# Start-up of the first embedding tile: split loads, redistribution of the first rounding copies between Scalar and Vector, fewer warm-up matmuls

A Trainium2 kernel in raw Bass, reviewed for correctness before it was run.

## The reference

~~~python
import numpy as np
import jax
import jax.numpy as jnp
def _softmax(x, axis=-1):
    return jax.nn.softmax(x, axis=axis)
def _gelu(x):
    return jax.nn.gelu(x, approximate=True)
def _silu(x):
    return jax.nn.silu(x)
def _sigmoid(x):
    return jax.nn.sigmoid(x)
def _layernorm(x, axis=-1, eps=1e-05):
    m = jnp.mean(x, axis=axis, keepdims=True)
    v = jnp.var(x, axis=axis, keepdims=True)
    return (x - m) / jnp.sqrt(v + eps)
def _scatter_add(tgt, idx, src, axis=0):
    return tgt.at[idx].add(src)
def _segment_sum(src, seg, n):
    return jax.ops.segment_sum(src, seg, n)
kernel_name = 'mk_rec_standalone_d1_rec_r8_d3ff70'
def setup_inputs(seed: int=0):
    np.random.seed(seed)
    _w = jnp.asarray
    def _rec_inputs():
        import jax
        import jax.numpy as jnp
        _rk = jax.random.key(seed)
        r_sae_features = jax.random.uniform(jax.random.fold_in(_rk, 1), (1024, 2048), jnp.float32, 0.0, 1)
        return r_sae_features
    r_sae_features = _rec_inputs()
    def _L0_rec_setup():
        import jax, jax.numpy as jnp
        import numpy as np
        B, N, D, O = (1024, 2048, 512, 512)
        key = jax.random.key(seed)
        ks = jax.random.split(key, 8)
        s = lambda k, shape, scale: jax.random.normal(k, shape, dtype=jnp.float32) * scale
        return {'sae_features': jax.random.uniform(ks[0], (B, N), dtype=jnp.float32), 'emb': s(ks[1], (N, D), 0.02), 'linear_w': s(ks[2], (O, N), 0.01), 'linear_b': s(ks[3], (O,), 0.01), 'mlp1_w': s(ks[4], (D, D), 0.04), 'mlp1_b': s(ks[5], (D,), 0.01), 'mlp2_w': s(ks[6], (O, D), 0.04), 'mlp2_b': s(ks[7], (O,), 0.01)}
    _L0_rec_all = _L0_rec_setup()
    _L0_rec_in = {k: v for k, v in _L0_rec_all.items() if k in ('emb', 'linear_w', 'linear_b', 'mlp1_w', 'mlp1_b', 'mlp2_w', 'mlp2_b')}
    del _L0_rec_all
    return {'r_sae_features': r_sae_features, 'L0_rec_emb': _L0_rec_in['emb'], 'L0_rec_linear_w': _L0_rec_in['linear_w'], 'L0_rec_linear_b': _L0_rec_in['linear_b'], 'L0_rec_mlp1_w': _L0_rec_in['mlp1_w'], 'L0_rec_mlp1_b': _L0_rec_in['mlp1_b'], 'L0_rec_mlp2_w': _L0_rec_in['mlp2_w'], 'L0_rec_mlp2_b': _L0_rec_in['mlp2_b']}
def reference(r_sae_features, L0_rec_emb, L0_rec_linear_w, L0_rec_linear_b, L0_rec_mlp1_w, L0_rec_mlp1_b, L0_rec_mlp2_w, L0_rec_mlp2_b):
    import jax
    import jax.numpy as jnp
    def _L0_rec_ref(sae_features, emb, linear_w, linear_b, mlp1_w, mlp1_b, mlp2_w, mlp2_b):
        import jax, jax.numpy as jnp
        import numpy as np
        B, N, D, O = (1024, 2048, 512, 512)
        sum_emb = sae_features @ emb
        sum_sq = sae_features * sae_features @ (emb * emb)
        interaction = 0.5 * (sum_emb * sum_emb - sum_sq)
        h = jax.nn.relu(interaction @ mlp1_w.T + mlp1_b)
        interaction_out = h @ mlp2_w.T + mlp2_b
        linear_out = sae_features @ linear_w.T + linear_b
        return linear_out + interaction_out
    y = _L0_rec_ref(r_sae_features, L0_rec_emb, L0_rec_linear_w, L0_rec_linear_b, L0_rec_mlp1_w, L0_rec_mlp1_b, L0_rec_mlp2_w, L0_rec_mlp2_b)
    return y
_drawn_inputs = setup_inputs
def setup_inputs(seed=0):
    import zlib
    import numpy as np
    out = dict(_drawn_inputs(seed))
    spreads = {}
    factors = {}
    for name, (base, spread) in spreads.items():
        noise = np.random.default_rng([zlib.crc32(name.encode()), seed]).standard_normal(out[name].shape)
        drawn = base * np.exp(spread * noise) if base else spread * noise
        out[name] = jnp.asarray(drawn.astype(out[name].dtype))
    for name, factor in factors.items():
        out[name] = (out[name] * factor).astype(out[name].dtype)
    return out
~~~

## The kernel before

This version passed the check below.

~~~python
from contextlib import ExitStack
import concourse.bass as bass
from concourse import mybir
F32 = mybir.dt.float32
F32R = mybir.dt.float32r
ALU = mybir.AluOpType
ACT = mybir.ActivationFunctionType
P = 128
EMB, LIN, SQ = range(3)
def build(nc, xT, emb, linT, w1T, w2T, bias, outT):
    KT, _, B = xT.shape
    D = emb.shape[2]
    DT = D // P
    NB = 512
    H = B // NB
    BANKS = DT * H
    assert BANKS == 8 and H == 2 and KT % 2 == 0 and KT >= 16
    W1_AT, W2_AT, HID_AT, U_AT = 0, DT, 2 * DT, 2 * DT + BANKS
    RESULTS = [(j, 0, NB) for j in range(BANKS - 1)] + [(BANKS - 1, 0, NB // 2), (BANKS - 1, NB // 2, NB)]
    WARM_UPS = 9
    with ExitStack() as ctx:
        def sb(name, shape, dt=F32):
            return ctx.enter_context(nc.sbuf_tensor(name, shape, dt))
        def sem(name):
            return ctx.enter_context(nc.semaphore(name))
        mov_hi = sb("mov_hi", [P, H * KT, NB], F32R)
        mov_lo = sb("mov_lo", [P, H * KT, NB], F32R)
        sta_hi = sb("sta_hi", [P, 2, D], F32R)
        sta_lo = sb("sta_lo", [P, 2, D], F32R)
        mov_raw = sb("mov_raw", [P, 2, B])
        sta_raw = sb("sta_raw", [P, 2, D])
        mov_sq = sb("mov_sq", [P, 2, B])
        sta_sq = sb("sta_sq", [P, 2, D])
        w_raw = sb("w_raw", [P, DT, D])
        act = sb("act", [P, BANKS, NB])
        lin = sb("lin", [P, BANKS, NB])
        b_sb = sb("b_sb", [P, 3, DT])
        zeros = sb("zeros", [P, NB], mybir.dt.bfloat16)
        psum = ctx.enter_context(nc.psum_tensor("psum", [P, BANKS, NB], F32))
        sta_loaded = [sem(f"sta_loaded{i}") for i in range(2)]
        mov_loaded = [sem(f"mov_loaded{i}") for i in range(2)]
        w1_loaded = sem("w1_loaded")
        w2_loaded = sem("w2_loaded")
        b_loaded = sem("b_loaded")
        x00_loaded = sem("x00_loaded")
        x00_hi_ready = sem("x00_hi_ready")
        zeros_ready = sem("zeros_ready")
        sta_hi_ready = sem("sta_hi_ready")
        sta_lo_ready = sem("sta_lo_ready")
        tile_done = sem("tile_done")
        x_hi_ready = sem("x_hi_ready")
        x_lo_ready = sem("x_lo_ready")
        x2_ready = sem("x2_ready")
        x2_hi_ready = sem("x2_hi_ready")
        x2_lo_ready = sem("x2_lo_ready")
        e2_ready = sem("e2_ready")
        s_summed = sem("s_summed")
        s_evicted = sem("s_evicted")
        lin_summed = sem("lin_summed")
        lin_evicted = sem("lin_evicted")
        q_summed = sem("q_summed")
        u_ready = sem("u_ready")
        u_hi_ready = sem("u_hi_ready")
        u_lo_ready = sem("u_lo_ready")
        mlp1_summed = sem("mlp1_summed")
        hid_ready = sem("hid_ready")
        hid_hi_ready = sem("hid_hi_ready")
        hid_lo_ready = sem("hid_lo_ready")
        mlp2_summed = sem("mlp2_summed")
        y_ready = sem("y_ready")
        w1_hi_ready = sem("w1_hi_ready")
        w1_lo_ready = sem("w1_lo_ready")
        w2_hi_ready = sem("w2_hi_ready")
        w2_lo_ready = sem("w2_lo_ready")
        stored = sem("stored")
        def pair(ap, k):
            return ap[:, bass.ds(k * H, H), :]
        def loads(k, slot):
            return (k - slot) * 8 + 16
        block = ctx.enter_context(nc.Block())
        @block.sync
        def _(sp):
            def load_sta(src, k, slot, wait=None):
                if wait is not None:
                    sp.wait_ge(sta_lo_ready, wait)
                sp.dma_start(sta_raw[:, slot, :], src[bass.ds(k, 1), :, :].rearrange("a p n -> p (a n)")
                             ).then_inc(sta_loaded[slot], 16)
            def load_mov(k, slot, free=None, wait=None):
                if free is not None:
                    sp.wait_ge(free, wait)
                sp.dma_start(mov_raw[:, slot, :], xT[bass.ds(k, 1), :, :].rearrange("a p n -> p (a n)")
                             ).then_inc(mov_loaded[slot], 16)
            load_sta(emb, 0, 0)
            sp.dma_start(mov_raw[:, 0, NB:], xT[0, :, NB:]).then_inc(mov_loaded[0], 16)
            load_sta(emb, 1, 1)
            load_mov(1, 1)
            sp.dma_start(b_sb[:], bias).then_inc(b_loaded, 16)
            with sp.Fori(1, KT // 2) as pair_no:
                k0 = pair_no * 2
                for i in range(2):
                    load_sta(emb, k0 + i, i, k0 + i - 1)
                    load_mov(k0 + i, i, x_lo_ready, k0 + i - 1)
            with sp.Fori(0, KT // 2) as pair_no:
                k0 = pair_no * 2
                for i in range(2):
                    load_sta(linT, k0 + i, i, k0 + i + KT - 1)
            sp.dma_start(w_raw[:], w1T.rearrange("t p n -> p t n")).then_inc(w1_loaded, 16)
            for k in range(2):
                load_mov(k, k, x_lo_ready, KT + k - 1)
                load_sta(emb, k, k, 2 * KT + k - 1)
            with sp.Fori(1, KT // 2) as pair_no:
                k0 = pair_no * 2
                for i in range(2):
                    load_mov(k0 + i, i, x2_lo_ready, k0 + i - 1)
                    load_sta(emb, k0 + i, i, k0 + i + 2 * KT - 1)
            sp.wait_ge(w1_lo_ready, 1)
            sp.dma_start(w_raw[:], w2T.rearrange("t p n -> p t n")).then_inc(w2_loaded, 16)
            for n, (j, c0, c1) in enumerate(RESULTS):
                h, o = divmod(j, DT)
                sp.wait_ge(y_ready, n + 1)
                sp.dma_start(outT[o, :, h * NB + c0:h * NB + c1], lin[:, j, c0:c1]).then_inc(stored, 16)
            sp.wait_ge(stored, 16 * len(RESULTS))
        @block.tensor
        def _(pe):
            def product(bank, d, sta, slot, mov, at, start, stop):
                return nc.tensor.matmul(psum[:, bank, :], sta[:, slot, d * P:(d + 1) * P],
                                        mov[:, bass.ds(at, 1), :].rearrange("p a n -> p (a n)"),
                                        start=start, stop=stop)
            def use_tile(p, k, slot, mov_hi_sem, mov_lo_sem, first=False, last=False, evicted=None, summed=None):
                pe.wait_ge(sta_hi_ready, k + (p * KT + 1))
                pe.wait_ge(mov_hi_sem, k + 1)
                pe.wait_ge(mov_lo_sem, k + 1)
                pe.wait_ge(sta_lo_ready, k + (p * KT + 1))
                for d in range(DT):
                    if evicted is not None:
                        pe.wait_ge(evicted, H * (d + 1))
                    for h in range(H):
                        product(h * DT + d, d, sta_hi, slot, mov_hi, k * H + h, first, False)
                        product(h * DT + d, d, sta_hi, slot, mov_lo, k * H + h, False, False)
                    for h in range(H):
                        mm = product(h * DT + d, d, sta_lo, slot, mov_hi, k * H + h, False, last)
                        if h == H - 1 and d == DT - 1:
                            mm.then_inc(tile_done, 1)
                        if summed is not None and (h, d) != (H - 1, DT - 1):
                            mm.then_inc(summed, 1)
            pe.wait_ge(zeros_ready, 1)
            for _ in range(WARM_UPS):
                nc.tensor.matmul(psum[:, BANKS - 1, :], zeros[:, 0:P], zeros[:], start=True, stop=True)
            pe.wait_ge(sta_hi_ready, 1)
            for h in range(H):
                pe.wait_ge((x00_hi_ready, x_hi_ready)[h], 1)
                for d in range(DT):
                    product(h * DT + d, d, sta_hi, 0, mov_hi, h, True, False)
            pe.wait_ge(sta_lo_ready, 1)
            for d in range(DT):
                for h in range(H):
                    product(h * DT + d, d, sta_lo, 0, mov_hi, h, False, False)
            pe.wait_ge(x_lo_ready, 1)
            for d in range(DT):
                for h in range(H):
                    mm = product(h * DT + d, d, sta_hi, 0, mov_lo, h, False, False)
            mm.then_inc(tile_done, 1)
            use_tile(EMB, 1, 1, x_hi_ready, x_lo_ready)
            with pe.Fori(1, KT // 2 - 1) as pair_no:
                k0 = pair_no * 2
                for i in range(2):
                    use_tile(EMB, k0 + i, i, x_hi_ready, x_lo_ready)
            use_tile(EMB, KT - 2, 0, x_hi_ready, x_lo_ready)
            use_tile(EMB, KT - 1, 1, x_hi_ready, x_lo_ready, last=True, summed=s_summed)
            use_tile(LIN, 0, 0, x_hi_ready, x_lo_ready, first=True, evicted=s_evicted)
            use_tile(LIN, 1, 1, x_hi_ready, x_lo_ready)
            with pe.Fori(1, KT // 2 - 1) as pair_no:
                k0 = pair_no * 2
                for i in range(2):
                    use_tile(LIN, k0 + i, i, x_hi_ready, x_lo_ready)
            use_tile(LIN, KT - 2, 0, x_hi_ready, x_lo_ready)
            use_tile(LIN, KT - 1, 1, x_hi_ready, x_lo_ready, last=True, summed=lin_summed)
            use_tile(SQ, 0, 0, x2_hi_ready, x2_lo_ready, first=True, evicted=lin_evicted)
            use_tile(SQ, 1, 1, x2_hi_ready, x2_lo_ready)
            with pe.Fori(1, KT // 2 - 1) as pair_no:
                k0 = pair_no * 2
                for i in range(2):
                    use_tile(SQ, k0 + i, i, x2_hi_ready, x2_lo_ready)
            def use_for_bank(h, d, k):
                product(h * DT + d, d, sta_hi, k % 2, mov_hi, k * H + h, False, False)
                product(h * DT + d, d, sta_hi, k % 2, mov_lo, k * H + h, False, False)
                return product(h * DT + d, d, sta_lo, k % 2, mov_hi, k * H + h, False, k == KT - 1)
            for k in (KT - 2, KT - 1):
                pe.wait_ge(sta_hi_ready, SQ * KT + k + 1)
                pe.wait_ge(x2_hi_ready, k + 1)
                pe.wait_ge(x2_lo_ready, k + 1)
                pe.wait_ge(sta_lo_ready, SQ * KT + k + 1)
                for d in range(DT):
                    mm = use_for_bank(0, d, k)
                    if k == KT - 1:
                        mm.then_inc(q_summed, 1)
            for d in range(DT):
                use_for_bank(1, d, KT - 2)
                use_for_bank(1, d, KT - 1).then_inc(q_summed, 1)
            def mlp_bank(o, w_at, at, bank, c0, c1):
                for d in range(DT):
                    for n, (w, m) in enumerate(((mov_hi, mov_hi), (mov_hi, mov_lo), (mov_lo, mov_hi))):
                        mm = nc.tensor.matmul(psum[:, bass.ds(bank, 1), c0:c1].rearrange("p a n -> p (a n)"),
                                              w[:, w_at + d, o * P:(o + 1) * P],
                                              m[:, bass.ds(at + d, 1), c0:c1].rearrange("p a n -> p (a n)"),
                                              start=(d == 0 and n == 0), stop=(d == DT - 1 and n == 2))
                return mm
            pe.wait_ge(w1_hi_ready, 1)
            pe.wait_ge(w1_lo_ready, 1)
            with pe.Fori(0, H) as half:
                j0 = half * DT
                pe.wait_ge(u_hi_ready, j0 + DT)
                pe.wait_ge(u_lo_ready, j0 + DT)
                for o in range(DT):
                    mlp_bank(o, W1_AT, j0 + U_AT, j0 + o, 0, NB).then_inc(mlp1_summed, 1)
            pe.wait_ge(w2_hi_ready, 1)
            pe.wait_ge(w2_lo_ready, 1)
            for j, c0, c1 in RESULTS:
                h, o = divmod(j, DT)
                if (o, c0) == (0, 0):
                    pe.wait_ge(hid_hi_ready, (h + 1) * DT)
                    pe.wait_ge(hid_lo_ready, (h + 1) * DT)
                bank = j
                if c0 > 0:
                    bank = 0
                    pe.wait_ge(y_ready, 1)
                mlp_bank(o, W2_AT, HID_AT + h * DT, bank, c0, c1).then_inc(mlp2_summed, 1)
        @block.scalar
        def _(eng):
            def sta_leading(p, k, slot, wait=True):
                eng.wait_ge(sta_loaded[slot], loads(k, slot) + p * KT * 8)
                if wait:
                    eng.wait_ge(tile_done, k + (p * KT - 1))
                nc.scalar.copy(sta_hi[:, slot, :], sta_raw[:, slot, :]).then_inc(sta_hi_ready, 1)
            def squares(k, slot, reused=True):
                eng.wait_ge(mov_loaded[slot], loads(k, slot) + KT * 8)
                eng.wait_ge(tile_done, k + (KT + 1))
                if reused:
                    eng.wait_ge(x2_lo_ready, k - 1)
                nc.scalar.activation(mov_sq[:, slot, :], mov_raw[:, slot, :], ACT.Square).then_inc(x2_ready, 1)
                nc.scalar.activation(pair(mov_hi, k), mov_raw[:, slot, :].rearrange("p (h n) -> p h n", h=H),
                                     ACT.Square).then_inc(x2_hi_ready, 1)
                eng.wait_ge(sta_loaded[slot], loads(k, slot) + SQ * KT * 8)
                if reused:
                    eng.wait_ge(sta_lo_ready, k + (SQ * KT - 1))
                nc.scalar.activation(sta_sq[:, slot, :], sta_raw[:, slot, :], ACT.Square).then_inc(e2_ready, 1)
                eng.wait_ge(tile_done, k + (SQ * KT - 1))
                nc.scalar.activation(sta_hi[:, slot, :], sta_raw[:, slot, :], ACT.Square
                                     ).then_inc(sta_hi_ready, 1)
            eng.dma_start(mov_raw[:, 0, 0:NB], xT[0, :, 0:NB]).then_inc(x00_loaded, 16)
            eng.wait_ge(x00_loaded, 16)
            nc.scalar.copy(mov_hi[:, 0, :], mov_raw[:, 0, 0:NB]).then_inc(x00_hi_ready, 1)
            eng.wait_ge(sta_hi_ready, 1)
            sta_leading(EMB, 1, 1, wait=False)
            with eng.Fori(1, KT // 2) as pair_no:
                k0 = pair_no * 2
                for i in range(2):
                    sta_leading(EMB, k0 + i, i)
            sta_leading(LIN, 0, 0)
            for n in range(BANKS):
                d, h = divmod(n, H)
                if n < BANKS - 1:
                    eng.wait_ge(s_summed, n + 1)
                else:
                    eng.wait_ge(tile_done, KT)
                nc.scalar.activation(act[:, h * DT + d, :], psum[:, h * DT + d, :], ACT.Square
                                     ).then_inc(s_evicted, 1)
            sta_leading(LIN, 1, 1)
            with eng.Fori(1, KT // 2) as pair_no:
                k0 = pair_no * 2
                for i in range(2):
                    sta_leading(LIN, k0 + i, i)
            for k in range(2):
                squares(k, k, reused=False)
            with eng.Fori(1, KT // 2 - 1) as pair_no:
                k0 = pair_no * 2
                for i in range(2):
                    squares(k0 + i, i)
            eng.wait_ge(w1_loaded, 16)
            nc.scalar.copy(mov_hi[:, W1_AT:W1_AT + DT, :], w_raw[:]).then_inc(w1_hi_ready, 1)
            for k in (KT - 2, KT - 1):
                squares(k, k % 2)
            with eng.Fori(0, BANKS, 1) as j:
                eng.wait_ge(u_ready, j + 1)
                nc.scalar.copy(mov_hi[:, bass.ds(j + U_AT, 1), :], act[:, bass.ds(j, 1), :]).then_inc(u_hi_ready, 1)
            eng.wait_ge(w2_loaded, 16)
            nc.scalar.copy(mov_hi[:, W2_AT:W2_AT + DT, :], w_raw[:]).then_inc(w2_hi_ready, 1)
            eng.wait_ge(b_loaded, 16)
            with eng.Fori(0, H) as half:
                j0 = half * DT
                for o in range(DT):
                    eng.wait_ge(mlp1_summed, j0 + (o + 1))
                    nc.scalar.activation(act[:, bass.ds(j0 + o, 1), :], psum[:, bass.ds(j0 + o, 1), :], ACT.Relu,
                                         bias=b_sb[:, 1, o:o + 1], scale=0.5).then_inc(hid_ready, 1)
                    nc.scalar.activation(mov_hi[:, bass.ds(j0 + (HID_AT + o), 1), :],
                                         psum[:, bass.ds(j0 + o, 1), :], ACT.Relu,
                                         bias=b_sb[:, 1, o:o + 1], scale=0.5).then_inc(hid_hi_ready, 1)
        @block.vector
        def _(dve):
            def sta_rest(p, k, slot, src, wait=True):
                dve.wait_ge(sta_hi_ready, k + (p * KT + 1))
                if p == SQ:
                    dve.wait_ge(e2_ready, k + 1)
                if wait:
                    dve.wait_ge(tile_done, k + (p * KT - 1))
                nc.vector.tensor_tensor(sta_lo[:, slot, :], src[:, slot, :], sta_hi[:, slot, :].bitcast(F32),
                                        ALU.subtract).then_inc(sta_lo_ready, 1)
            def split_x(k, slot, wait=True):
                dve.wait_ge(mov_loaded[slot], loads(k, slot))
                raw = mov_raw[:, slot, :].rearrange("p (h n) -> p h n", h=H)
                nc.vector.tensor_copy(pair(mov_hi, k), raw).then_inc(x_hi_ready, 1)
                sta_rest(EMB, k, slot, sta_raw, wait)
                dve.wait_ge(x_hi_ready, k + 1)
                nc.vector.tensor_tensor(pair(mov_lo, k), raw, pair(mov_hi, k).bitcast(F32),
                                        ALU.subtract).then_inc(x_lo_ready, 1)
            def x2_rest(k, slot):
                dve.wait_ge(x2_ready, k + 1)
                dve.wait_ge(x2_hi_ready, k + 1)
                nc.vector.tensor_tensor(pair(mov_lo, k), mov_sq[:, slot, :].rearrange("p (h n) -> p h n", h=H),
                                        pair(mov_hi, k).bitcast(F32), ALU.subtract).then_inc(x2_lo_ready, 1)
            nc.vector.memset(zeros[:], 0.0).then_inc(zeros_ready, 1)
            dve.wait_ge(sta_loaded[0], 16)
            nc.vector.tensor_copy(sta_hi[:, 0, :], sta_raw[:, 0, :]).then_inc(sta_hi_ready, 1)
            dve.wait_ge(mov_loaded[0], 16)
            nc.vector.tensor_copy(mov_hi[:, 1, :], mov_raw[:, 0, NB:]).then_inc(x_hi_ready, 1)
            sta_rest(EMB, 0, 0, sta_raw, wait=False)
            dve.wait_ge(x00_hi_ready, 1)
            dve.wait_ge(x_hi_ready, 1)
            nc.vector.tensor_tensor(pair(mov_lo, 0), mov_raw[:, 0, :].rearrange("p (h n) -> p h n", h=H),
                                    pair(mov_hi, 0).bitcast(F32), ALU.subtract).then_inc(x_lo_ready, 1)
            split_x(1, 1, wait=False)
            with dve.Fori(1, KT // 2) as pair_no:
                k0 = pair_no * 2
                for i in range(2):
                    split_x(k0 + i, i)
            with dve.Fori(0, KT // 2) as pair_no:
                k0 = pair_no * 2
                for i in range(2):
                    sta_rest(LIN, k0 + i, i, sta_raw)
            x2_rest(0, 0)
            sta_rest(SQ, 0, 0, sta_sq)
            dve.wait_ge(b_loaded, 16)
            for n in range(BANKS):
                d, h = divmod(n, H)
                if n < BANKS - 1:
                    dve.wait_ge(lin_summed, n + 1)
                else:
                    dve.wait_ge(tile_done, 2 * KT)
                nc.vector.tensor_scalar(lin[:, h * DT + d, :], psum[:, h * DT + d, :], b_sb[:, 0, d:d + 1], None,
                                        ALU.add).then_inc(lin_evicted, 1)
            x2_rest(1, 1)
            sta_rest(SQ, 1, 1, sta_sq)
            with dve.Fori(1, KT // 2 - 1) as pair_no:
                k0 = pair_no * 2
                for i in range(2):
                    x2_rest(k0 + i, i)
                    sta_rest(SQ, k0 + i, i, sta_sq)
            dve.wait_ge(w1_hi_ready, 1)
            nc.vector.tensor_tensor(mov_lo[:, W1_AT:W1_AT + DT, :], w_raw[:],
                                    mov_hi[:, W1_AT:W1_AT + DT, :].bitcast(F32), ALU.subtract
                                    ).then_inc(w1_lo_ready, 1)
            for k in (KT - 2, KT - 1):
                x2_rest(k, k % 2)
                sta_rest(SQ, k, k % 2, sta_sq)
            with dve.Fori(0, H) as half:
                j0 = half * DT
                for d in range(DT):
                    dve.wait_ge(q_summed, j0 + (d + 1))
                    bank = bass.ds(j0 + d, 1)
                    nc.vector.tensor_tensor(act[:, bank, :], act[:, bank, :], psum[:, bank, :], ALU.subtract
                                            ).then_inc(u_ready, 1)
                for d in range(DT):
                    dve.wait_ge(u_hi_ready, j0 + (d + 1))
                    at = bass.ds(j0 + (U_AT + d), 1)
                    nc.vector.tensor_tensor(mov_lo[:, at, :], act[:, bass.ds(j0 + d, 1), :],
                                            mov_hi[:, at, :].bitcast(F32), ALU.subtract).then_inc(u_lo_ready, 1)
            dve.wait_ge(w2_hi_ready, 1)
            nc.vector.tensor_tensor(mov_lo[:, W2_AT:W2_AT + DT, :], w_raw[:],
                                    mov_hi[:, W2_AT:W2_AT + DT, :].bitcast(F32), ALU.subtract
                                    ).then_inc(w2_lo_ready, 1)
            with dve.Fori(0, BANKS, 1) as j:
                dve.wait_ge(hid_ready, j + 1)
                dve.wait_ge(hid_hi_ready, j + 1)
                at = bass.ds(j + HID_AT, 1)
                nc.vector.tensor_tensor(mov_lo[:, at, :], act[:, bass.ds(j, 1), :],
                                        mov_hi[:, at, :].bitcast(F32), ALU.subtract).then_inc(hid_lo_ready, 1)
            for n, (j, c0, c1) in enumerate(RESULTS):
                o, bank = j % DT, j if c0 == 0 else 0
                dve.wait_ge(mlp2_summed, n + 1)
                nc.vector.scalar_tensor_tensor(out=lin[:, j, c0:c1], in0=psum[:, bank, c0:c1],
                                               scalar=b_sb[:, 2, o:o + 1], in1=lin[:, j, c0:c1],
                                               op0=ALU.add, op1=ALU.add).then_inc(y_ready, 1)
def kernel(r_sae_features, L0_rec_emb, L0_rec_linear_w, L0_rec_linear_b, L0_rec_mlp1_w, L0_rec_mlp1_b,
           L0_rec_mlp2_w, L0_rec_mlp2_b):
    import numpy as np
    import concourse.bacc as bacc
    from concourse.bass_utils import run_bass_kernel_spmd
    def tiled(a):
        a = np.ascontiguousarray(a)
        return a.reshape(a.shape[0] // P, P, a.shape[1])
    x = np.asarray(r_sae_features)
    biases = np.stack([np.asarray(b) for b in (L0_rec_linear_b, L0_rec_mlp1_b, L0_rec_mlp2_b)])
    O = biases.shape[1]
    arrays = {
        "xT": tiled(x.T),
        "emb": tiled(np.asarray(L0_rec_emb)),
        "linT": tiled(np.asarray(L0_rec_linear_w).T),
        "w1T": tiled(np.asarray(L0_rec_mlp1_w).T),
        "w2T": tiled(np.asarray(L0_rec_mlp2_w).T),
        "bias": np.ascontiguousarray(biases.reshape(3, O // P, P).transpose(2, 0, 1)),
    }
    nc = bacc.Bacc("TRN2", target_bir_lowering=False, num_devices=1)
    ins = [nc.dram_tensor(n, a.shape, mybir.dt.from_np(a.dtype), kind="ExternalInput").ap() for n, a in arrays.items()]
    outT = nc.dram_tensor("outT", (O // P, P, x.shape[0]), F32, kind="ExternalOutput").ap()
    build(nc, *ins, outT)
    r = run_bass_kernel_spmd(nc, [arrays], core_ids=[0])
    return np.ascontiguousarray(r.results[0]["outT"].reshape(O, x.shape[0]).T)
~~~

## The change

The change aims to start the first real matmuls sooner. The first stationary tile of `emb` is loaded as two column halves on two issuing queues, and the first half of `xT` tile 0 now leads the sync queue. Vector rounds the first `xT` half and the first `emb` half while Scalar rounds the second `emb` half, so TensorE can begin on output blocks 0 and 1 before blocks 2 and 3 are ready. With less time to cover, the warm-up matmuls drop from 9 to 6.

~~~diff
--- before.py
+++ after.py
@@ -16,9 +16,9 @@
     BANKS = DT * H
     assert BANKS == 8 and H == 2 and KT % 2 == 0 and KT >= 16
     W1_AT, W2_AT, HID_AT, U_AT = 0, DT, 2 * DT, 2 * DT + BANKS
     RESULTS = [(j, 0, NB) for j in range(BANKS - 1)] + [(BANKS - 1, 0, NB // 2), (BANKS - 1, NB // 2, NB)]
-    WARM_UPS = 9
+    WARM_UPS = 6
     with ExitStack() as ctx:
         def sb(name, shape, dt=F32):
             return ctx.enter_context(nc.sbuf_tensor(name, shape, dt))
         def sem(name):
@@ -43,8 +43,10 @@
         w2_loaded = sem("w2_loaded")
         b_loaded = sem("b_loaded")
         x00_loaded = sem("x00_loaded")
         x00_hi_ready = sem("x00_hi_ready")
+        e00_loaded = sem("e00_loaded")
+        e00_hi_ready = sem("e00_hi_ready")
         zeros_ready = sem("zeros_ready")
         sta_hi_ready = sem("sta_hi_ready")
         sta_lo_ready = sem("sta_lo_ready")
         tile_done = sem("tile_done")
@@ -89,9 +91,10 @@
                 if free is not None:
                     sp.wait_ge(free, wait)
                 sp.dma_start(mov_raw[:, slot, :], xT[bass.ds(k, 1), :, :].rearrange("a p n -> p (a n)")
                              ).then_inc(mov_loaded[slot], 16)
-            load_sta(emb, 0, 0)
+            sp.dma_start(mov_raw[:, 0, 0:NB], xT[0, :, 0:NB]).then_inc(x00_loaded, 16)
+            sp.dma_start(sta_raw[:, 0, D // 2:], emb[0, :, D // 2:]).then_inc(sta_loaded[0], 16)
             sp.dma_start(mov_raw[:, 0, NB:], xT[0, :, NB:]).then_inc(mov_loaded[0], 16)
             load_sta(emb, 1, 1)
             load_mov(1, 1)
             sp.dma_start(b_sb[:], bias).then_inc(b_loaded, 16)
@@ -145,12 +148,14 @@
                             mm.then_inc(summed, 1)
             pe.wait_ge(zeros_ready, 1)
             for _ in range(WARM_UPS):
                 nc.tensor.matmul(psum[:, BANKS - 1, :], zeros[:, 0:P], zeros[:], start=True, stop=True)
-            pe.wait_ge(sta_hi_ready, 1)
+            pe.wait_ge(e00_hi_ready, 1)
             for h in range(H):
                 pe.wait_ge((x00_hi_ready, x_hi_ready)[h], 1)
                 for d in range(DT):
+                    if (h, d) == (0, DT // 2):
+                        pe.wait_ge(sta_hi_ready, 1)
                     product(h * DT + d, d, sta_hi, 0, mov_hi, h, True, False)
             pe.wait_ge(sta_lo_ready, 1)
             for d in range(DT):
                 for h in range(H):
@@ -246,12 +251,11 @@
                 nc.scalar.activation(sta_sq[:, slot, :], sta_raw[:, slot, :], ACT.Square).then_inc(e2_ready, 1)
                 eng.wait_ge(tile_done, k + (SQ * KT - 1))
                 nc.scalar.activation(sta_hi[:, slot, :], sta_raw[:, slot, :], ACT.Square
                                      ).then_inc(sta_hi_ready, 1)
-            eng.dma_start(mov_raw[:, 0, 0:NB], xT[0, :, 0:NB]).then_inc(x00_loaded, 16)
-            eng.wait_ge(x00_loaded, 16)
-            nc.scalar.copy(mov_hi[:, 0, :], mov_raw[:, 0, 0:NB]).then_inc(x00_hi_ready, 1)
-            eng.wait_ge(sta_hi_ready, 1)
+            eng.dma_start(sta_raw[:, 0, 0:D // 2], emb[0, :, 0:D // 2]).then_inc(e00_loaded, 16)
+            eng.wait_ge(sta_loaded[0], 16)
+            nc.scalar.copy(sta_hi[:, 0, D // 2:], sta_raw[:, 0, D // 2:]).then_inc(sta_hi_ready, 1)
             sta_leading(EMB, 1, 1, wait=False)
             with eng.Fori(1, KT // 2) as pair_no:
                 k0 = pair_no * 2
                 for i in range(2):
@@ -318,12 +322,15 @@
                 dve.wait_ge(x2_hi_ready, k + 1)
                 nc.vector.tensor_tensor(pair(mov_lo, k), mov_sq[:, slot, :].rearrange("p (h n) -> p h n", h=H),
                                         pair(mov_hi, k).bitcast(F32), ALU.subtract).then_inc(x2_lo_ready, 1)
             nc.vector.memset(zeros[:], 0.0).then_inc(zeros_ready, 1)
-            dve.wait_ge(sta_loaded[0], 16)
-            nc.vector.tensor_copy(sta_hi[:, 0, :], sta_raw[:, 0, :]).then_inc(sta_hi_ready, 1)
+            dve.wait_ge(x00_loaded, 16)
+            nc.vector.tensor_copy(mov_hi[:, 0, :], mov_raw[:, 0, 0:NB]).then_inc(x00_hi_ready, 1)
+            dve.wait_ge(e00_loaded, 16)
+            nc.vector.tensor_copy(sta_hi[:, 0, 0:D // 2], sta_raw[:, 0, 0:D // 2]).then_inc(e00_hi_ready, 1)
             dve.wait_ge(mov_loaded[0], 16)
             nc.vector.tensor_copy(mov_hi[:, 1, :], mov_raw[:, 0, NB:]).then_inc(x_hi_ready, 1)
+            dve.wait_ge(e00_hi_ready, 1)
             sta_rest(EMB, 0, 0, sta_raw, wait=False)
             dve.wait_ge(x00_hi_ready, 1)
             dve.wait_ge(x_hi_ready, 1)
             nc.vector.tensor_tensor(pair(mov_lo, 0), mov_raw[:, 0, :].rearrange("p (h n) -> p h n", h=H),
~~~

## The check

The check is the build for the chip, then a run in the instruction-level simulator with its race detector on. The run must end, and the outputs must be finite and agree with the reference within bounds. The ways it can end:

A. it passes
B. a data race: two accesses to the same memory (SBUF, PSUM or DRAM) that nothing orders, a PSUM bank conflict among them
C. a semaphore race: a wait that different increments can meet, or an increment or clear that is not ordered with a wait and can change what the wait sees
D. deadlock or hang: instructions wait on each other for ever, whether the build finds the cycle, the simulator stops, or the run times out
E. NaN or inf turns up in an output or on the way
F. wrong values: finite, but they differ from the reference by more than the check allows
G. a read of memory that was never written or still holds another tile's data, or an access out of bounds
H. the build refuses the kernel: no space, an operand or instruction that the hardware rules do not allow, or a check of the builder such as low-precision accumulation
I. the chip stops the program with an error

## The review, before the run

Only tile 0 of the EMB pass changes. The risk is in the split of `sta_raw[:, 0, :]` and `sta_hi[:, 0, :]`, and in semaphores whose producer moved.

**`sta_raw` slot 0, writes and reads.**
- Columns 0:256 come from the Scalar-queue DMA (`e00_loaded`). Columns 256:512 come from the sync-queue DMA (`sta_loaded[0]`).
- Vector copies the first half after `dve.wait_ge(e00_loaded, 16)`. Scalar copies the second half after `eng.wait_ge(sta_loaded[0], 16)`.
- `sta_rest(EMB, 0, ...)` reads all 512 columns on Vector. The first half is covered by its own `e00_loaded` wait. The second is covered through `sta_hi_ready >= 1`, which Scalar raises only after waiting for that DMA. The earlier version used the same transitive ordering for `mov_raw[:, 0, 0:NB]`.

**`sta_raw` slot 0, reuse.** The load for k=2 waits for `sta_lo_ready >= 1`. That increment follows both rounding copies, both DMAs and the subtraction, so no reader or writer is still in flight.

**`sta_hi` slot 0.**
- Vector writes 0:256 (`e00_hi_ready`) and Scalar writes 256:512 (`sta_hi_ready`).
- TensorE waits for `e00_hi_ready` before d=0,1, which read columns 0:256. It waits for `sta_hi_ready` at `(h, d) == (0, DT // 2)`. With DT=4 and D=512 that is d=2, column 256, exactly the boundary. Every h=1 product comes after both waits.
- Vector's read in `sta_rest` has `dve.wait_ge(e00_hi_ready, 1)` for its own earlier write and `sta_hi_ready >= 1` for Scalar's. The same-engine read-after-write is therefore guarded.
- The k=2 overwrite by `sta_leading` waits for `tile_done >= 1`. TensorE reaches that only after `sta_lo_ready >= 1`, so Vector's read is finished too.

**`mov_hi[:, 0, :]` and `mov_raw[:, 0, 0:NB]`.**
- Vector now writes `mov_hi[:, 0, :]` after `x00_loaded`. TensorE waits for `x00_hi_ready`, and Vector waits for it again before computing `mov_lo`.
- Reloading `mov_raw` slot 0 for k=2 needs `x_lo_ready >= 1`, which comes after those reads.
- The later SQ overwrite by Scalar waits for `tile_done >= KT + 1`, which orders it behind Vector's write through TensorE.

**Counts.**
- `sta_loaded[0]` still gains 16 for tile 0, because the other half uses its own semaphore. `loads(2, 0)` = 32 still means tile 2 has landed, and each pass still contributes 8·KT.
- `mov_loaded[0]` still gains 16 from the NB: half.
- `sta_hi_ready` gets one increment for tile 0, so the `k + p*KT + 1` thresholds hold.
- `e00_loaded` and `x00_loaded` each have one DMA and a threshold of 16, the full completion count described by the Trainium skill's page "DMA: Bandwidth & Descriptors".

**Semaphore ownership.** Previously Vector made the first `sta_hi_ready` increment and Scalar had to wait for it. Now every increment comes from Scalar in program order, so dropping `eng.wait_ge(sta_hi_ready, 1)` leaves no ambiguity. The second `sta_loaded[0]` DMA cannot be issued before Scalar's wait for 16 has passed, since it depends on `sta_lo_ready >= 1`.

**Deadlock.** The initial DMAs have no waits. Vector needs `x00_loaded`, `e00_loaded`, `mov_loaded[0]`, then Scalar's `sta_hi_ready`. Scalar needs only `sta_loaded[0]` and `sta_loaded[1]` before its loop. There is no cycle.

**PSUM and warm-ups.** Six zero matmuls write bank 7 instead of nine. The first real product there has `start=True`, so the number does not affect the result. The engine and order of every PSUM access are unchanged.

**Build and numerics.** The half slices are ordinary unit-step slices, fp32 on both sides of each DMA. Both Scalar and Vector already produced float32r tiles in the passing version. `lo` is still raw minus the stored `hi`, so the split remains consistent. Two more semaphores bring the total to about 40.

The place deserving least trust is `sta_rest(EMB, 0, ...)`, which gathers four producers on two engines and two queues. All four are covered by the waits above.

A 95%, B 2%, C 1%, D 0.5%, E 0.2%, F 0.4%, G 0.4%, H 0.4%, I 0.1%.

Forecast: A.

## The result

The version passed the check.

## Which parts matter

Each of these was run through the same check:

- the change without its part at lines 93 to 93 (from `load_sta(emb, 0, 0)`) of the kernel before: failed with a data race ("RaceCondition: Single-core race (core 0) / WRITE(sta_raw) without proper synchronization with prior op WRITE(sta_raw) that updates sta_loaded0 to 16, but this WRITE only waited on sta_loaded0 >= 0. Both are SDMA packets (numbered per (queue, engine) ring, over the whole run, in the order their producers registered them): prior is packets on HWDGE queue of SP (qSPDynamicHW) engines 0,1,2,3,4,5,6,7,8,9,10,11,12,13,14,15 (#0 on engine 0); current is packets on HWDGE queue of Activation (qActDynamicHW) engines 0,1,2,3,4,5,6,7,8,9,10,11,12,13,14,15 (#0 on eng")
- the change without its part at lines 250 to 326 (from `eng.dma_start(mov_raw[:, 0, 0:NB], xT[0, :, 0:NB]).then_inc(x00_loaded`) of the kernel before: failed with a data race ("RaceCondition: Single-core race (core 0) / WRITE(mov_raw) without proper synchronization with prior op WRITE(mov_raw) that updates x00_loaded to 16, but this WRITE only waited on x00_loaded >= 0. Both are SDMA packets (numbered per (queue, engine) ring, over the whole run, in the order their producers registered them): prior is packets on HWDGE queue of SP (qSPDynamicHW) engines 0,1,2,3,4,5,6,7,8,9,10,11,12,13,14,15 (#0 on engine 0); current is packets on HWDGE queue of Activation (qActDynamicHW) engines 0,1,2,3,4,5,6,7,8,9,10,11,12,13,14,15 (#0 on engin")

## Why

The change holds because each first-tile buffer half has exactly one loader, one rounder and one semaphore chain. The two runs with a part left out show what happens when the first of these fails.

**One loader per half.** Tile 0 needs four loads.
- Sync issues `mov_raw[:, 0, 0:NB]` (`x00_loaded`), `sta_raw[:, 0, D // 2:]` (`sta_loaded[0]`) and `mov_raw[:, 0, NB:]` (`mov_loaded[0]`).
- Scalar issues `sta_raw[:, 0, 0:D // 2]` (`e00_loaded`).

These ranges do not overlap, so the two queues need no order between them.

With `load_sta(emb, 0, 0)` put back, Sync writes all of slot 0 while Scalar writes its first half. That run failed on two unordered writes of `sta_raw`. With the Scalar and Vector parts put back, `mov_raw[:, 0, 0:NB]` was loaded from both queues, and that run failed on two unordered writes of `mov_raw`. Moving a load therefore meant deleting it on one engine and adding it on the other.

By the code, both variants also left a semaphore without a raiser: `x00_loaded` in the first, `e00_loaded` and with it `e00_hi_ready` in the second. The race was what was reported.

**Rounding into `sta_hi` slot 0.** Vector fills columns 0 to 255 and Scalar fills 256 to 511. TensorE waits for `e00_hi_ready` before its first real product, and for `sta_hi_ready` at `if (h, d) == (0, DT // 2):`. With `DT` 4, d = 2 starts at column 256, which is Scalar's boundary. Placing that wait at d = 3 would have let the d = 2 product read unfinished columns (not run).

**The subtraction `sta_rest(EMB, 0, 0, sta_raw, wait=False)`.** It reads both halves of `sta_raw` and `sta_hi`.
- Scalar's half and its load are covered by `sta_hi_ready >= 1`, since Scalar copies only after `eng.wait_ge(sta_loaded[0], 16)`.
- Vector's own half is covered by the added `dve.wait_ge(e00_hi_ready, 1)`. The old `sta_hi_ready` wait no longer covers it, because Scalar now raises that semaphore. Leaving the added line out was not run.

**Counts.** Tile 0 still adds 16 to `sta_loaded[0]`, so `loads(2, 0)` = 32 still means that tile 2 has arrived. Tile 0 adds one to `sta_hi_ready`, because the other half has its own semaphore. Raising `sta_hi_ready` for both halves would have made every threshold `k + (p * KT + 1)` one too weak (not run).

All `sta_hi_ready` increments now come from Scalar in program order. The removed `eng.wait_ge(sta_hi_ready, 1)`, which had kept Scalar's first increment behind Vector's, is no longer needed.

**Reuse.** Reloading slot 0 for tile 2 waits for `sta_lo_ready >= 1`, which follows both copies and both loads. `mov_raw` slot 0 waits for `x_lo_ready >= 1` in the same way.

**Warm-ups.** They write bank 7 from TensorE, and the first product there has `start=True`, so six or nine give the same numbers.

**Not settled.** Both left-out runs stop at a duplicated load. They do not test the two waits for column halves, the counts or `WARM_UPS` one by one; those rest on reading the code and on the whole version passing.

## On a chip

The pass says nothing about whether six warm-ups are enough: by the Trainium skill's page on TensorE, the array leaves its half-rate clock after roughly 3.4 µs of activity, and six cold 512-column matmuls at about 427 ns each come to about 2.6 µs. That affects speed only, and no timing was shown. Nothing shown tells whether Scalar's and Vector's float32r rounding agree on a chip, though the kernel subtracts the stored `hi` in either case.

## The review in hindsight

The review was right. The deciding step was to take `sta_raw` and `sta_hi` slot 0 half by half, name the writer of each, and find the wait that covers each in `sta_rest`. Its line "TensorE waits for `e00_hi_ready` before d=0,1" and the sum d=2, column 256, settled the new split on the TensorE side.

The ownership paragraph also mattered: it explained why the removed `eng.wait_ge(sta_hi_ready, 1)` was safe to remove, instead of only noting that it had gone.

Its statement that "`e00_loaded` and `x00_loaded` each have one DMA" no longer held in either left-out run: by the code, the first left `x00_loaded` with no DMA, and the second gave `x00_loaded` two and `e00_loaded` none. The race reported in each was a load of the same bytes from a second queue. It gave the least trust to `sta_rest`, which no run above isolates. No step of the argument was found wrong.

## What to carry to other kernels

When a load moves from one issuing engine to another, list every DMA that writes the buffer and check that any two with overlapping ranges are ordered, for instance by a wait on the first one's full completion count, directly or through the instructions that waited for it. In both runs above where the old load stayed beside the new one, the detector reported two unordered writes from two queues. When one producer is split into two, give the new half its own semaphore so that the old thresholds keep their meaning, and recheck every reader for both halves. That includes the engine's own earlier write: the Trainium skill's VectorE page says that the drain between Vector instructions does not make a same-engine read-after-write safe.
